# A change to a kernel

A Trainium2 kernel in raw Bass. Each change is traced through the code before it is run; then its result is given, and at the end why.

## The inputs

The reference program's inputs, by name, type and shape:

~~~text
L0_attn_x: float32 [8, 512, 128]
L0_attn_ln_g: float32 [128]
L0_attn_ln_b: float32 [128]
L0_attn_w_xproj: float32 [128, 192]
L0_attn_w_dt: float32 [64, 128]
L0_attn_b_dt: float32 [128]
L0_attn_A_log: float32 [128, 64]
L0_attn_D_ssm: float32 [128]
L0_attn_w_ssm_out: float32 [128, 128]
L0_attn_wq: float32 [128, 128]
L0_attn_wk: float32 [128, 32]
L0_attn_wv: float32 [128, 32]
L0_attn_wo: float32 [128, 128]
L0_attn_rel_bias: float32 [65, 16]
L0_attn_w_wm: float32 [128, 128]
L0_attn_b_wm: float32 [128]
L0_attn_episodic: float32 [1, 512, 16]
L0_attn_w_dc1: float32 [16, 64]
L0_attn_b_dc1: float32 [64]
L0_attn_w_dc2: float32 [64, 128]
L0_attn_b_dc2: float32 [128]
L0_attn_w_imp: float32 [128, 1]
L0_attn_b_imp: float32 [1]
L0_attn_w_conv: float32 [128, 4]
L0_attn_b_conv: float32 [128]
L0_ffn_kernel: float32 [128, 128]
L0_ffn_bias: float32 [128]
L0_ffn_a: float32 [128, 16]
L0_ffn_b: float32 [16, 128]
~~~

## The kernel

This version passes the check below. Parts that the changes do not touch are left out, as marked.

~~~python
from contextlib import ExitStack
import concourse.bass as bass
from concourse import mybir
F32 = mybir.dt.float32
BF16 = mybir.dt.bfloat16
ALU = mybir.AluOpType
ACT = mybir.ActivationFunctionType
AX = mybir.AxisListType
NB = 8
L = 512
D = 128
NT = L // 128
H, KVH, HD = 16, 4, 8
REP = H // KVH
W = 32
NBLK = L // W
# ... lines 17 to 24 left out
EPS = 1e-5
# ... lines 26 to 30 left out
RW_ATTN, RW_SSM, RW_CONV, RW_MEM, MEM_MIX = 0.2, 0.45, 0.15, 0.2, 0.3
ROUND = 12582912.0
RELPAD = 160
PRE = {n: i for i, n in enumerate(["xaT", "xnT", "dtpre", "v", "B", "C", "q", "k"])}
MEM = {n: i for i, n in enumerate(["es0", "pt0", "conv", "es1", "es2", "pt1", "es3", "pt2", "pt3"])}
TAIL = {n: i for i, n in enumerate(["proj", "back", "zT", "ffn"])}
N_PRE, N_MEM, N_TAIL = len(PRE), len(MEM), len(TAIL)
JOB_AT = {13: ("t", "back"), 15: ("p", "xaT"), 17: ("p", "xnT"), 19: ("p", "dtpre"), 21: ("p", "v"),
          23: ("t", "zT"), 26: ("t", "ffn"), 30: ("m", "es0"), 34: ("p", "B"), 35: ("p", "C"), 37: ("m", "pt0"),
          40: ("m", "conv"), 43: ("m", "es1"), 47: ("m", "es2"), 51: ("m", "pt1"), 53: ("m", "es3"),
          57: ("m", "pt2"), 59: ("m", "pt3"), 60: ("p", "q"), 62: ("p", "k")}
EMPTY_LAG = 0
LAST_PROJECT = {60: (0, 1), 61: (2, 3), 62: (4, 5)}
# ... lines 44 to 62 stand in the diff
    return SCORES_AT.get(s - lag)
def memory_tile_at(s, lag):
# ... lines 65 to 71 stand in the diff
POOL_Q = 3
def on_pool(s):
    return s % 4 == 3 or s % 8 == 5
def products(s, pool):
# ... lines 76 to 78 left out
UNIT_PAIRS = UNITS // 2
N_PARTS_DMA = 9
SP = {n: i + 1 for i, n in enumerate(
    ["abs", "relu", "exp", "sum", "less", "ln", "lost", "log1p", "dt", "u", "hi", "r", "mid", "lo"])}
# ... lines 83 to 89 stand in the diff
def hybrid_block_kernel(nc, x, ln_g, ln_b, w_xproj, w_dt, b_dt, A_log, D_ssm, w_ssm_out, wq, wk, wv,
                        wo, rel_bias, w_wm, b_wm, episodic, w_dc1, b_dc1, w_dc2, b_dc2, w_conv,
                        b_conv, ffn_w, ffn_bias, ffn_a, ffn_b, rel_dram, out):
    ctx = ExitStack()
    with ctx:
        def sb(name, shape, dt=F32):
            return ctx.enter_context(nc.sbuf_tensor(name, shape, dt))
        def sem(name):
            return ctx.enter_context(nc.semaphore(name))
        bank = [ctx.enter_context(nc.psum_tensor(f"bank{i}", [128, 512], F32)) for i in range(8)]
        uP, yP, sP, ptP, jobP = bank[0:4], bank[4], bank[5], bank[6], bank[7]
# ... lines 101 to 107 stand in the diff
        w_B2 = sb("w_B2", [D, 2, NS])
        w_C2 = sb("w_C2", [D, 2, NS])
        w_dt_s = sb("w_dt_s", [DTR, D])
        wq_s = sb("wq_s", [D, H * HD])
# ... lines 112 to 140 left out
        fa = sb("fa", [D, RANK])
        faT = sb("faT", [RANK, D])
        fb = sb("fb", [RANK, D])
        bias_row = sb("bias_row", [1, D])
# ... lines 145 to 153 stand in the diff
        xaT = [sb(f"xaT{p}", [D, LP]) for p in range(2)]
        xnT = sb("xnT", [D, L])
        B2 = [sb(f"B2_{p}", [128, L]) for p in range(2)]
        C2 = [sb(f"C2_{p}", [128, L]) for p in range(2)]
        sp_e, sp_r = (t[:, :, :].rearrange("p t d -> p (t d)") for t in (xn, xa))
# ... lines 159 to 173 left out
        q4 = sb("q4", [128, NBLK, REP, W])
        k4 = sb("k4", [128, KVH, LP])
        vw = sb("vw", [3 * W, NBLK, KVH, HD])
# ... lines 177 to 186 left out
        ao_q = sb("ao_q", [128, NBLK, KVH * HD])
# ... lines 188 to 197 left out
        fT = sb("fT", [D, L])
        x1 = sb("x1", [128, NT, D])
        outb = sb("outb", [128, NT, D])
        st2 = sb("st2", [128, NT, 6])
# ... lines 202 to 207 stand in the diff
        w_first, w_in = sem("w_first"), sem("w_in")
        a_in = sem("a_in")
        rel_out, bias_in = sem("rel_out"), sem("bias_in")
        bias_done = sem("bias_done")
        pool_zeros = sem("pool_zeros")
        w_scaled = sem("w_scaled")
        const_ready = sem("const_ready")
        pt_clean = sem("pt_clean")
        init = sem("init")
        u_ready = sem("u_ready")
        exp_done, dbx_done, scan_done = sem("exp_done"), sem("dbx_done"), sem("scan_done")
        prod_done, red_done, y_evac = sem("prod_done"), sem("red_done"), sem("y_evac")
        s_ready, s_max = sem("s_ready"), sem("s_max")
# ... lines 221 to 227 stand in the diff
        parts_in, v_in = sem("parts_in"), sem("v_in")
        rows_out = sem("rows_out")
        wide_in = [sem(f"wide_in{c}") for c in range(SLOTS)]
        urows_out, uodd_out, gbx_done = sem("urows_out"), sem("uodd_out"), sem("gbx_done")
        uwide_in = [sem(f"uwide_in{c}") for c in range(U_SLOTS)]
        uodd_in = [sem(f"uodd_in{c}") for c in range(2)]
        head_tables = sem("head_tables")
        delta_weight = sem("delta_weight")
        m_max, m_exp, m_inv, m_diag = sem("m_max"), sem("m_exp"), sem("m_inv"), sem("m_diag")
        out_ready, out_done = sem("out_ready"), sem("out_done")
        COUNT = {"p": N_PRE, "m": N_MEM, "t": N_TAIL}
        INDEX = {"p": PRE, "m": MEM, "t": TAIL}
        def wait(eng, s, value):
            if isinstance(value, int) and value <= 0:
                return
            eng.wait_ge(s, value)
# ... lines 244 to 264 left out
        def first(B):
            return isinstance(B, int) and B == 0
        def last(B):
            return isinstance(B, int) and B == NB - 1
        INIT = {n: i + 1 for i, n in enumerate(
# ... lines 270 to 273 left out
        N_FIRST_DMA, N_W_DMA, N_WO_DMA = 13, 14, 16
        def softplus_step(eng, B, name):
            steps = {"lost": (sp_t, sp_t, sp_e, ALU.subtract),
                     "log1p": (sp_l, sp_l, sp_t, ALU.subtract),
                     "dt": (dtv, sp_l, sp_r, ALU.add),
                     "u": (uv, dtv, xnT, ALU.mult)}
# ... lines 280 to 295 left out
        def _(sp):
            def x_load(B, tile, landed):
                src = x[B] if isinstance(B, int) else x[bass.ds(B, 1)].rearrange("a l d -> (a l) d")
                sp.dma_start(tile[:, :, :], src.rearrange("(t p) d -> p t d", p=128)).then_inc(landed, 16)
            x_load(0, x_sb, x_in)
            n = 0
            for dst, src in ((g_col, column(ln_g)), (b_col, column(ln_b)), (w_dti[:, :], w_xproj[:, 0:DTR]),
# ... lines 303 to 306 left out
                sp.dma_start(dst, src).then_inc(w_first, 16)
# ... lines 308 to 318 left out
            def widen_u(B, p, m):
# ... lines 320 to 323 left out
                for j in range(2):
                    row = p * 64 + 4 * m + j
                    src = bass.AP(flat.tensor, flat.offset + row * L, [[0, 64], [2 * L, 2], [1, L]])
                    sp.dma_start(uwide[m % U_SLOTS][64 * j:64 * j + 64, :, :], src).then_inc(uwide_in[m % U_SLOTS], 16)
            def widen_odd(B, p, m):
# ... lines 329 to 332 left out
                for j in range(2):
                    row = p * 64 + 32 + 8 * m + 2 + j
                    src = bass.AP(flat.tensor, flat.offset + row * L, [[0, 64], [4 * L, 2], [1, L]])
                    sp.dma_start(uodd[m % 2][64 * j:64 * j + 64, :, :], src).then_inc(uodd_in[m % 2], 16)
            def widen(B, p, m):
# ... lines 338 to 340 left out
                flat = dt_rows.rearrange("a d t -> (a d t)")
                for j in range(2):
                    row = p * D + 64 * (m % 2) + 2 * (m // 2) + j
# ... lines 344 to 351 stand in the diff
                    elif not last(B):
                        widen(B + 1, 1 - p, m + SLOTS - UNIT_PAIRS)
                    if m % 4 == 3:
                        if m // 4 + U_SLOTS < GROUPS // 2:
                            widen_u(B, p, m // 4 + U_SLOTS)
                        elif not last(B):
                            widen_u(B + 1, 1 - p, m // 4 + U_SLOTS - GROUPS // 2)
                    if m % 8 == 7:
                        if m // 8 + 2 < 4:
                            widen_odd(B, p, m // 8 + 2)
                        elif not last(B):
# ... lines 363 to 365 left out
                    if m == ROWS_AT["residual"]:
                        x_load(B, x1, xres_in)
                    if m in VALUE_DMA_AT and not first(B):
                        window_values(B, VALUE_DMA_AT[m])
                    if not last(B):
# ... lines 371 to 374 left out
            def load_weights():
                n = 0
                for dst, src in ((bconv_col, column(b_conv)), (bwm_col, column(b_wm)), (bdc2_col, column(b_dc2)),
# ... lines 378 to 383 left out
                    sp.dma_start(dst, src).then_inc(w_in, 16)
                    n += 1
                assert n == N_W_DMA
            def load_output_weights():
                sp.wait_ge(wo_clean, 1)
                for c in range(4):
# ... lines 390 to 396 stand in the diff
                    sp.wait_ge(const_ready, 3)
                else:
                    wait(sp, u_ready, B * N_VEC + 3)
                for j, m in (divmod(n, 4) for n in which):
                    blocks = [n for n in range(NBLK) if 0 <= n - 1 + j < NBLK and (n - 1 + j) % 4 == m]
# ... lines 402 to 409 left out
            def bias_back():
                sp.wait_ge(rel_out, 16)
                flat = rel_dram.rearrange("h q k -> (h q k)")
                for r in range(REP):
                    src = bass.AP(flat.tensor, flat.offset + r * W * RELPAD + W,
                                  [[RELPAD - 1, W], [REP * W * RELPAD, KVH], [1, 3 * W]])
                    sp.dma_start(bias3[r * W:(r + 1) * W, 1, :, :], src).then_inc(bias_in, 16)
            def front(B, p):
# ... lines 418 to 428 left out
                for at in VALUE_DMA_AT.values():
                    window_values(B, at)
                load_output_weights()
            def store(B, p):
                wait(sp, out_ready, B + 1)
                dst = out[B] if isinstance(B, int) else out[bass.ds(B, 1)].rearrange("a l d -> (a l) d")
# ... lines 435 to 438 left out
        def _(act):
            def decay_rates():
# ... lines 441 to 446 left out
                act.wait_ge(init, INIT["A_e"])
                nc.scalar.activation(A_rep[:, :], A_rep[:, :], ACT.Copy, scale=-1.0).then_inc(init, 1)
                nc.scalar.activation(relpad[:, W:W + 2 * W + 1], bank[3][0:H, 0:2 * W + 1], ACT.Copy,
# ... lines 450 to 456 stand in the diff
                    act.wait_ge(init, INIT["hid"])
                    nc.scalar.activation(hidT, jobP[0:64, :], ACT.Gelu, bias=bdc1_col[:, :]).then_inc(init, 1)
                if s == 2:
# ... lines 460 to 462 left out
                    nc.scalar.activation(decTs[:, :], decT, ACT.Copy, scale=float(D) ** -0.5).then_inc(init, 1)
                if s == 3:
                    act.wait_ge(init, INIT["dec_t"])
                    nc.scalar.activation(dec_m[:, :, :].rearrange("p c d -> p (c d)"), jobP[:, :], ACT.Copy,
                                         scale=RW_MEM * MEM_MIX).then_inc(init, 1)
                    nc.scalar.activation(wf_abs[:, :], wf[:, :], ACT.Abs).then_inc(init, 1)
                if s == 5:
                    act.wait_ge(init, INIT["w_bc"])
                    nc.scalar.activation(wsc[:, 0:1], jobP[:, 0:1], ACT.Copy).then_inc(init, 1)
                if s == 6:
# ... lines 473 to 479 stand in the diff
                ins.then_inc(ln_step, 1)
            def normalise2(B):
                wait(act, l2_step, B * N_L2 + L2["nb"])
                wait(act, out_done, B * 16 + 1)
                for t in range(NT):
                    ins = nc.scalar.activation(z[:, t, :], x1[:, t, :], ACT.Identity, bias=nbz[:, t:t + 1],
                                               scale=rz[:, t:t + 1])
                ins.then_inc(l2_step, 1)
# ... lines 488 to 494 stand in the diff
                    ins = nc.scalar.activation(q4[:, :, r, :], job[:, :].rearrange("p (n q) -> p n q", q=W), ACT.Copy,
                                               scale=q_mask[:, r:r + 1])
                return ins
            def key_copies(half, job):
                for g in (2 * half, 2 * half + 1):
                    ins = nc.scalar.activation(k4[32 * g:32 * g + 32, g, HALO:HALO + L], job[32 * g:32 * g + 32, :],
                                               ACT.Copy)
# ... lines 502 to 505 left out
            def pre_job(name, B, p, front=False):
# ... lines 507 to 511 left out
                if name == "xaT":
                    ins = nc.scalar.activation(xaT[p][:, HALO:HALO + L], job[:, :], ACT.Copy)
                elif name == "xnT":
                    ins = nc.scalar.activation(xnT[:, :], job[:, :], ACT.Identity, bias=b_col, scale=g_col)
                elif name in "BC":
                    ins = nc.scalar.activation((B2 if name == "B" else C2)[p][:, :], job[:, :], ACT.Copy)
# ... lines 518 to 526 left out
                elif name == "v":
                    wait(act, v_in, B * 16 * N_V_DMA)
                    ins = nc.scalar.activation(v_tok[:, :, :, :].rearrange("p t g h -> p (t g) h"),
                                               job[:, 0:128].rearrange("p (a h) -> p a h", h=HD), ACT.Copy)
# ... lines 531 to 534 left out
            def softplus_exp(B):
                wait(act, sp_step, B * N_SP + SP["relu"])
                nc.scalar.activation(sp_e[:, :], sp_e[:, :], ACT.Exp, scale=-1.0).then_inc(sp_step, 1)
# ... lines 538 to 540 left out
                nc.scalar.activation(sp_t[:, :], sp_t[:, :], ACT.Copy, bias=-1.0).then_inc(sp_step, 1)
# ... lines 542 to 544 left out
            def high_parts(B):
                wait(act, parts_in, B * 16 * N_PARTS_DMA)
                wait(act, sp_step, B * N_SP + SP["u"])
                nc.scalar.activation(parts[:, 0, :], uv[:, :], ACT.Copy).then_inc(sp_step, 1)
            def mid_parts(B):
                wait(act, sp_step, B * N_SP + SP["r"])
                nc.scalar.activation(parts[:, 1, :], res[:, :], ACT.Copy).then_inc(sp_step, 1)
            def front(B, p):
                ln_apply(B)
                scale_xn(B)
                act.wait_ge(const_ready, 1)
                for name in PRE:
                    if name == "dtpre":
                        decay_rates()
                    if name == "B":
                        softplus_exp(B)
# ... lines 561 to 572 left out
            def unit_exp(B, s):
# ... lines 574 to 580 left out
                nc.scalar.activation(to, wide[m % SLOTS][:, s % 2, :], ACT.Exp,
                                     scale=A_rep[:, g:g + 1]).then_inc(exp_done, 1)
            def y_copy(B):
                wait(act, red_done, (B + 1) * GROUPS)
                nc.scalar.activation(yT[:, :], yP[:, :], ACT.Copy).then_inc(y_evac, 1)
            def probabilities(B, k, half):
                if half == 0:
                    wait(act, s_max, B * NBLK + k + 1)
                    wait(act, pt_ready, B * NBLK + k - 1)
                    wait(act, p_inv, B * NBLK + k - 3)
                for g in (2 * half, 2 * half + 1):
                    ins = nc.scalar.activation(prob[:, k % 2, g, :], s_sb[:, k % 2, g, :], ACT.Exp,
                                               bias=nmax[:, k % 2, g:g + 1], scale=-1.0,
# ... lines 594 to 596 left out
            def probT_copy(B, k):
                wait(act, pt_ready, B * NBLK + k + 1)
                wait(act, pv_ready, B * NBLK + k)
                nc.scalar.activation(probT[:, :, :].rearrange("p g t -> p (g t)"), ptP[0:3 * W, :], ACT.Copy) \
                    .then_inc(pt_evac, 1)
            def raw_copy(B, k):
                wait(act, pv_ready, B * NBLK + k + 1)
                wait(act, turned, B * NBLK + k - 1)
                nc.scalar.activation(ao_raw[:, k % 2, :], ptP[:, 0:128], ACT.Copy).then_inc(raw_evac, 1)
            def heads_copy(B):
                wait(act, heads_ready, B + 2)
                nc.scalar.activation(aoT[:, :, :, :].rearrange("p c r q -> p (c r q)"), ptP[:, :], ACT.Copy,
                                     scale=RW_ATTN).then_inc(heads_evac, 1)
# ... lines 610 to 618 left out
            def mem_diag(B, t):
                wait(act, m_inv, B * NT + t + 1)
                nc.scalar.activation(mdiag[:, t % 2, :], ident[:, :], ACT.Copy, scale=minv[:, t:t + 1]).then_inc(m_diag, 1)
            def memT_copy(B, t):
# ... lines 623 to 625 left out
                nc.scalar.activation(mprobT[:, :, t * 128:(t + 1) * 128],
                                     jobP[:, :].rearrange("p (c t) -> p c t", c=4), ACT.Copy).then_inc(done["m"], 1)
# ... lines 628 to 632 left out
            def conv_tanh(B):
                nc.scalar.activation(cv_a[:, :], cv_v[:, :], ACT.Tanh, scale=0.5).then_inc(cv_step, 1)
# ... lines 635 to 637 left out
            def zT_copy(B):
                wait_job(act, "t", B, "zT")
                nc.scalar.activation(zT[:, :], jobP[:, :], ACT.Copy).then_inc(done["t"], 1)
            def empty_job(fam, name, B, p):
                if fam == "p":
                    if not last(B):
                        pre_job(name, B + 1, 1 - p)
                elif name == "zT":
                    if not first(B):
                        zT_copy(B - 1)
                elif name == "conv":
# ... lines 649 to 655 stand in the diff
                    elif not last(B):
                        unit_exp(B + 1, s + AHEAD - UNITS)
                    if first(B):
                        setup_step(s - SETUP_AT)
                    else:
                        if s == 0:
                            heads_copy(B - 1)
                        if s == AT["y_copy"]:
                            y_copy(B - 1)
                        if s == AT["proj_copy"]:
                            proj_copy(B - 1)
                        if s == AT["normalise2"]:
                            normalise2(B - 1)
                    for half in range(2):
                        k = block_at(s, EXP_LAG[half])
                        if k is not None:
                            probabilities(B, k, half)
                    k = block_at(s, PT_COPY_LAG)
                    if k is not None:
                        probT_copy(B, k)
                    k = block_at(s, RAW_COPY_LAG)
                    if k is not None:
                        raw_copy(B, k)
                    t = memory_tile_at(s, M_EXP_LAG)
                    if t is not None:
                        mem_exp(B, t)
                    t = memory_tile_at(s, M_DIAG_LAG)
                    if t is not None:
# ... lines 684 to 687 left out
                    if fam == "p" and name in "qk" and not last(B):
                        second_half(name, B + 1)
                    if s == AT["tanh"]:
                        conv_tanh(B)
                    if not last(B):
                        if s == AT["ln_apply"]:
                            ln_apply(B + 1)
                        if s == AT["scale_xn"]:
                            scale_xn(B + 1)
                        if s == AT["softplus_exp"]:
                            softplus_exp(B + 1)
                        if s == AT["softplus_logs"]:
                            softplus_logs(B + 1)
                        if s == AT["high"]:
                            high_parts(B + 1)
                        if s == AT["mid"]:
                            mid_parts(B + 1)
            def tail(B, p):
# ... lines 706 to 708 left out
                normalise2(B)
# ... lines 710 to 712 left out
        def _(pe):
            mm = nc.tensor.matmul
            def transposes(srcs, rows, step, job=jobP):
                for c, src in enumerate(srcs):
                    ins = nc.tensor.transpose(job[0:rows, c * step:(c + 1) * step], src, ident[:, :])
# ... lines 718 to 720 left out
            pe.wait_ge(a_in, 16 * 3)
            nc.tensor.transpose(bank[2][:, 0:D], alog2[:, :, :].rearrange("p j n -> p (j n)"), ident[:, :]).then_inc(init, 1)
            nc.tensor.transpose(bank[3][0:H, 0:2 * W + 1], rel_raw[:, :], ident[0:2 * W + 1, 0:2 * W + 1]).then_inc(init, 1)
            pe.wait_ge(w_first, 16 * N_FIRST_DMA)
# ... lines 725 to 731 stand in the diff
                    pe.wait_ge(init, INIT["epi_c"])
                    mm(jobP[0:64, :], w_dc1_s[:, :], epiT, start=True, stop=True).then_inc(init, 1)
                if s == 2:
                    pe.wait_ge(init, INIT["gelu"])
# ... lines 736 to 747 left out
                    nc.tensor.transpose(jobP[0:RANK, 0:D], fa[:, :], ident[:, :]).then_inc(init, 1)
                if s == 7:
                    pe.wait_ge(init, INIT["fa_c"])
                    mm(jobP[:, 0:D], faT[:, :], fb[:, :], start=True, stop=True).then_inc(init, 1)
# ... lines 752 to 757 stand in the diff
                    f, b, n = before[0]
                    wait(pe, done[f], job_count(f, b, n))
            def filled(ins, fam, B, name):
                ins.then_inc(ready[fam], 1)
                before[0] = (fam, B, name)
            def pre_job(name, B, p, front=False):
# ... lines 764 to 768 left out
                if name == "xaT":
                    wait(pe, ln_step, B * N_LN + LN["xa"])
                    ins = transposes([xa[:, t, :] for t in range(NT)], 128, 128, job)
                elif name == "xnT":
                    wait(pe, ln_step, B * N_LN + LN["xn"])
                    ins = transposes([xn[:, t, :] for t in range(NT)], 128, 128, job)
# ... lines 775 to 821 left out
            def scores(B, p, k):
                if k == 0:
                    wait(pe, done["p"], job_count("p", B, "k"))
                wait(pe, s_max, B * NBLK + k)
                wait(pe, ao_norm, B * NBLK + max(0, k - TURN_AHEAD))
                mm(sP[:, 0:KVH * 3 * W], q4[:, k, :, :].rearrange("p r q -> p (r q)"), k4[:, :, k * W:k * W + 3 * W],
                   start=True, stop=True).then_inc(s_ready, 1)
            def prob_transposes(B, k):
                wait(pe, p_exp, B * NBLK + k + 1)
                wait(pe, raw_evac, B * NBLK + k)
# ... lines 832 to 836 left out
            def values(B, p, k):
                if k == 0:
                    wait(pe, v_in, (B + 1) * 16 * N_V_DMA)
                wait(pe, pt_evac, B * NBLK + k + 1)
                for g in range(KVH):
                    ins = mm(ptP[32 * g:32 * g + HD, 0:128], vw[:, k, g, :], probT[:, g, :], start=True, stop=True)
                ins.then_inc(pv_ready, 1)
            def turn(B, k):
                wait(pe, raw_evac, B * NBLK + k + 1)
                wait(pe, ao_norm, B * NBLK + k)
                nc.tensor.transpose(sP[:, KVH * 3 * W:], ao_raw[:, k % 2, :], ident[:, :]).then_inc(turned, 1)
            def heads(B):
                wait(pe, ao_norm, (B + 1) * NBLK)
                transposes([ao_q[:, 4 * a:4 * a + 4, :].rearrange("p k c -> p (k c)") for a in range(4)], 128, 128, ptP) \
                    .then_inc(heads_ready, 1)
            def conv_tap(B, p, tap):
# ... lines 853 to 897 left out
            def ffn_begin(B):
                fill("t", B, "ffn")
# ... lines 900 to 902 left out
            def tail_job(name, B, p):
                if name != "ffn":
# ... lines 905 to 908 left out
                elif name == "zT":
                    wait(pe, l2_step, B * N_L2 + L2["z"])
# ... lines 911 to 914 left out
            def body(B, p):
                before[0] = ("p", B, "k")
                for s in range(UNITS):
                    if s + AHEAD < UNITS:
                        unit_u(B, p, s + AHEAD)
                    elif not last(B):
# ... lines 921 to 923 left out
                    else:
                        if s == AT["reduce"]:
                            reduce_group(B - 1, GROUPS - 1)
                        if 0 <= s - AT["project"] < N_PROJ:
                            project(B - 1, 1 - p, s - AT["project"])
                    if s >= AT["reduce"] + 4 and (s - AT["reduce"]) % 4 == 0:
                        reduce_group(B, (s - AT["reduce"]) // 4 - 1)
# ... lines 931 to 945 stand in the diff
                        if s == JOB_SLOT["conv"] - 1 + tap // 2:
                            conv_tap(B, p, tap)
                    fam, name = JOB_AT.get(s, ("", ""))
                    if s == AT["ffn"] and not first(B):
# ... lines 950 to 952 left out
                    if fam == "p" and not last(B):
# ... lines 954 to 956 left out
                    if last(B):
                        for n in LAST_PROJECT.get(s, ()):
                            project(B, p, n)
            def tail(B, p):
# ... lines 961 to 967 left out
                tail_job("ffn", B, p)
            run_batches(pe, front, body, tail)
        @block.vector
        def _(dve):
            v = nc.vector
            dve.sem_inc(out_done, 1)
            def first_tables():
# ... lines 975 to 977 left out
                v.tensor_scalar(w_dtiT[:, :], bank[0][0:DTR, 0:D], 1.0, None, ALU.mult).then_inc(delta_weight, 1)
                v.tensor_reduce(q_mask[:, :], ident[:, :].rearrange("p (g r h) -> p r g h", g=KVH, r=REP), AX.XY,
                                ALU.add).then_inc(head_tables, 1)
                v.tensor_scalar(wk_rep[:, :].rearrange("p (g r h) -> p g r h", g=KVH, r=REP),
                                wk_s[:, :].rearrange("p (g h) -> p g h", g=KVH).unsqueeze(2)
                                .to_broadcast([D, KVH, REP, HD]), 1.0, None, ALU.mult).then_inc(head_tables, 1)
                dve.wait_ge(head_tables, 1)
                v.tensor_scalar(q_mask[:, :], q_mask[:, :], -float(HD) ** -0.5, None, ALU.mult).then_inc(head_tables, 1)
                dve.wait_ge(delta_weight, 3)
                v.tensor_scalar(w_delta[:, :], bank[1][:, 0:D], 1.0, None, ALU.mult).then_inc(delta_weight, 1)
            def finish_bias():
                dve.wait_ge(bias_in, 16 * REP)
                for row in (0, 2):
                    v.tensor_scalar(bias3[:, row, :, W * (row == 0):3 * W - W * (row == 2)],
                                    bias3[:, 1, :, W * (row == 0):3 * W - W * (row == 2)], 1.0, None, ALU.mult)
                v.memset(bias3[:, 0, :, 0:W], -MASKED)
# ... lines 994 to 1000 stand in the diff
                    v.tensor_scalar(bwm_s[:, :], bwm_col, RW_MEM, None, ALU.mult)
                    for k in range(TAPS):
                        ins = v.tensor_scalar(convdiag[:, k, :], ident[:, :], wconv_s[:, k:k + 1], None, ALU.mult)
                    ins.then_inc(w_scaled, 1)
                    dve.wait_ge(w_scaled, 2)
                    v.scalar_tensor_tensor(w_x[:, :], w_ssm[:, :], dssm_col, w_x[:, :], ALU.mult, ALU.add).then_inc(w_scaled, 1)
# ... lines 1007 to 1012 left out
                if s == 5:
                    dve.wait_ge(init, INIT["w_c"])
                    v.reciprocal(wsc[:, 3:4], wsc[:, 0:1]).then_inc(init, 1)
                    dve.wait_ge(init, INIT["w_r"])
                    v.tensor_scalar(wsc[:, 1:2], wsc[:, 3:4], 7.0, None, ALU.mult)
                    v.tensor_scalar(wsc[:, 2:3], wsc[:, 0:1], 1.0 / 7.0, None, ALU.mult).then_inc(init, 1)
                    dve.wait_ge(init, INIT["w_s"])
                    v.tensor_scalar(wf_abs[:, :], wf[:, :], wsc[:, 1:2], ROUND, ALU.mult, ALU.add).then_inc(init, 1)
# ... lines 1021 to 1023 left out
                    v.tensor_scalar(wf_abs[:, :], wf_abs[:, :], -8.0, wsc[:, 2:3], ALU.max, ALU.mult).then_inc(init, 1)
                if s == 7:
                    dve.wait_ge(init, INIT["ab"])
                    v.tensor_tensor(W2[:, :], wf_abs[:, :], jobP[:, 0:D], ALU.add).then_inc(init, 1)
            def ln_stats(B):
                wait(dve, x_in, B * 16 + 16)
                for t in range(NT):
                    ins = v.bn_stats(st[:, t, :], x_sb[:, t, :])
                ins.then_inc(ln_step, 1)
            def ln_stats_there(B):
                dve.wait_ge(ln_step, B * N_LN + LN["stats"])
            def ln_aggr(B):
# ... lines 1036 to 1064 stand in the diff
                part_step(v, B, "r")
                part_step(v, B, "lo")
            def unit_input(B, p, s):
                if s == 0:
# ... lines 1069 to 1073 left out
                v.tensor_tensor(uP[s % 4][:, :], uP[s % 4][:, :], B2[p][:, :], ALU.mult).then_inc(dbx_done, 1)
            def unit_scan(B, s):
# ... lines 1076 to 1082 left out
                    kept, into = decay[:, q, :], uP[q]
                wait(dve, prod_done, B * PAIRS + s // 2 - 3)
                v.tensor_tensor_scan(hst[:, s % 8, :], kept, into[:, :], 0.0, ALU.mult,
                                     ALU.add).then_inc(scan_done, 1)
# ... lines 1087 to 1094 stand in the diff
                    ins = v.tensor_tensor_reduce(s_sb[:, k % 2, g, :], sP[:, g * 3 * W:(g + 1) * 3 * W],
                                                 bias3[:, row, g, :], 1.0, BIG, ALU.add, ALU.min,
                                                 nmax[:, k % 2, g:g + 1])
                ins.then_inc(s_max, 1)
            def inverse_sums(B, k):
                wait(dve, p_exp, B * NBLK + k + 1)
                v.reciprocal(pinv[:, k % 4, :], psum_r[:, k % 4, :]).then_inc(p_inv, 1)
            def output_norm(B, k):
                wait(dve, turned, B * NBLK + k + 1)
                wait(dve, p_inv, B * NBLK + k + 1)
                wait(dve, heads_ready, B)
                v.tensor_tensor(ao_q[:, k, :].rearrange("p (g h) -> p g h", h=HD),
                                sP[:, KVH * 3 * W:].rearrange("p (g c) -> p g c", c=W)[:, :, 0:HD],
                                pinv[:, k % 4, :].unsqueeze(2).to_broadcast([128, KVH, HD]), ALU.mult).then_inc(ao_norm, 1)
# ... lines 1109 to 1111 left out
            def mem_inv(B, t):
                wait(dve, m_exp, B * NT + t + 1)
                v.reciprocal(minv[:, t:t + 1], msum[:, t:t + 1]).then_inc(m_inv, 1)
            def conv_gate(B):
                wait(dve, cv_step, B * N_CV + CV["tanh"])
                wait(dve, ready["t"], B * N_TAIL - N_TAIL + 1)
                v.scalar_tensor_tensor(cv_a[:, :], jobP[:, :], bconv_col, cv_a[:, :], ALU.add, ALU.mult).then_inc(cv_step, 1)
                wait(dve, cv_step, B * N_CV + CV["cs"])
                dve.sem_inc(done["m"], 1)
            def residual(B):
                wait_job(dve, "t", B, "back")
                wait(dve, xres_in, B * 16 + 16)
                v.tensor_tensor(x1[:, :, :], jobP[:, :].rearrange("p (t d) -> p t d", t=NT), x1[:, :, :], ALU.add) \
                    .then_inc(l2_step, 1)
                dve.wait_ge(l2_step, B * N_L2 + L2["x1"])
                dve.sem_inc(done["t"], 1)
                for t in range(NT):
                    ins = v.bn_stats(st2[:, t, :], x1[:, t, :])
                ins.then_inc(l2_step, 1)
            def stats2_there(B):
                dve.wait_ge(l2_step, B * N_L2 + L2["stats"])
            def aggr2(B):
# ... lines 1134 to 1145 stand in the diff
                    .then_inc(out_ready, 1)
                dve.wait_ge(out_ready, B + 1)
                dve.sem_inc(done["t"], 1)
            def body(B, p):
                for s in range(UNITS):
                    if s == AT["ln_aggr"] and not last(B):
                        ln_stats_there(B + 1)
                    k = block_at(s, BIAS_LAG)
                    if k is not None:
                        scores_there(B, k)
                    if s == AT["aggr2"] and not first(B):
# ... lines 1157 to 1166 left out
                    k = block_at(s, BIAS_LAG)
                    if k is not None:
                        bias_and_max(B, k)
                    k = block_at(s, INV_LAG)
                    if k is not None:
                        inverse_sums(B, k)
                    k = block_at(s, NORM_LAG)
                    if k is not None:
                        output_norm(B, k)
                    t = memory_tile_at(s, M_MAX_LAG)
                    if t is not None:
                        mem_max(B, t)
                    t = memory_tile_at(s, M_INV_LAG)
                    if t is not None:
                        mem_inv(B, t)
                    if s == AT["gate"]:
                        conv_gate(B)
                    if not first(B):
                        if s == AT["residual"]:
# ... lines 1186 to 1194 stand in the diff
                        if s == AT["ln_stats"]:
# ... lines 1196 to 1218 stand in the diff
            g.affine_select(out=ident[:, :], in_=ident[:, :], compare_op=ALU.not_equal, fill=1.0, base=0,
                            pattern=[[-1, 128]], channel_multiplier=1).then_inc(const_ready, 1)
            def other_constants():
                g.memset(k4[:, :, :], 0.0).then_inc(const_ready, 1)
# ... lines 1223 to 1229 left out
                turn = 2
                pool.wait_ge(pool_zeros, turn)
                for part in range(3):
# ... lines 1233 to 1236 left out
                    turn += 1
                    pool.wait_ge(pool_zeros, turn)
                for j in range(2):
                    rows = sel_red[64 * j:64 * j + 64, :, :]
                    ins = g.affine_select(out=rows, in_=rows, compare_op=ALU.not_equal, fill=1.0, base=-j,
                                          pattern=[[-2, GROUPS], [1, 32]], channel_multiplier=0)
                    if j == 0:
                        ins.then_inc(pool_zeros, 1)
# ... lines 1245 to 1255 stand in the diff
            def pair_product(B, p, m):
                wait(pool, scan_done, B * UNITS + 2 * m + 2)
                if m % 2 == 0:
                    wait(pool, red_done, B * GROUPS + m // 2 - 1)
                g.tensor_tensor(prod[:, 2 * (m % 4):2 * (m % 4) + 2, :], hst[:, 2 * (m % 4):2 * (m % 4) + 2, :],
                                C2[p][:, :].unsqueeze(1).to_broadcast([128, 2, L]), ALU.mult).then_inc(prod_done, 1)
            def pool_input(B, p, s):
                i, q = divmod(s, 4)
                if s == 3:
                    wait(pool, done["p"], job_count("p", B, "B"))
                if q == POOL_Q and i % 2 == 0:
                    wait(pool, uwide_in[(i // 2) % U_SLOTS], (B * (GROUPS // 2 // U_SLOTS) + i // 2 // U_SLOTS + 1) * 32)
                if q != POOL_Q and i % 4 == 1:
# ... lines 1269 to 1276 stand in the diff
                        pair_product(B, p, s // 2)
                    for ahead in (4, 5, 6):
                        t = s + ahead
                        if s % 2 == 1 and (t == s + 6 and t % 4 == 3 or t == s + 4 and t % 8 == 5):
                            if t < UNITS:
                                pool_input(B, p, t)
                            elif not last(B):
                                pool_input(B + 1, 1 - p, t - UNITS)
                    if not first(B):
# ... lines 1286 to 1293 stand in the diff
                        for name in ("r", "lo"):
                            if s == AT[name]:
                                part_step(g, B + 1, name)
# ... lines 1297 to 1320 left out
~~~

## The check

Each version is built for the chip and then run in the instruction-level simulator with its race detector on. The run must end, and the outputs must be finite and agree with the reference within bounds. A version can fail by a data race, a semaphore race, a deadlock, NaN or inf, wrong values, a read of memory that it has not written, or a refusal by the build. The simulator fills memory that was never written with NaN and refuses most reads of bytes that still belong to an earlier tile.

## Change 1, to the kernel above

~~~diff
--- before.py
+++ after.py
@@ -44,19 +44,19 @@
 JOB_SLOT = {name: s for s, (_, name) in JOB_AT.items()}
 AT = {
     "reduce": 3, "y_copy": 5, "project": 1, "proj_copy": 12, "residual": 14, "aggr2": 16, "root2": 17,
-    "shift2": 20, "normalise2": 21, "ffn": 25, "output": 29,
-    "ln_stats": 1, "ln_aggr": 3, "ln_vars": 4, "ln_root": 7, "ln_shift": 10, "ln_apply": 12, "scale_xn": 13, "softplus_exp": 20,
+    "normalise2": 20, "ffn": 25, "output": 29,
+    "ln_stats": 3, "ln_aggr": 4, "ln_root": 5, "ln_apply": 13, "scale_xn": 14, "softplus_exp": 20,
     "softplus_logs": 21, "lost": 22, "log1p": 23, "dt": 24, "u": 25, "high": 28, "r": 30,
     "mid": 33, "lo": 35,
     "tanh": 40, "gate": 42,
 }
 SETUP_AT = 5
 ROWS_AT = {"store": 15, "residual": 21, "rows": 14}
-VALUE_DMA_AT = {3: (0, 1, 2, 3, 4, 5), 4: (6, 7, 8), 5: (9, 10, 11)}
+VALUE_DMA_AT = {1: (0, 1, 2, 3, 4, 5), 2: (6, 7, 8), 3: (9, 10, 11)}
 PART_DMA_AT = {16: 0, 18: 1, 20: 2}
 M_MAX_LAG, M_EXP_LAG, M_INV_LAG, M_DIAG_LAG = 2, 3, 4, 5
 SCORES_AT = {6 + 3 * k: k for k in range(NBLK)}
-BIAS_LAG, EXP_LAG, INV_LAG, PT_LAG, PT_COPY_LAG, PV_LAG, RAW_COPY_LAG, TURN_LAG, NORM_LAG = 2, (3, 4), 8, 6, 6, 8, 8, 10, 11
+BIAS_LAG, EXP_LAG, INV_LAG, PT_LAG, PT_COPY_LAG, PV_LAG, RAW_COPY_LAG, TURN_LAG, NORM_LAG = 2, (3, 4), 8, 6, 6, 8, 8, 9, 10
 TURN_AHEAD = 3
 AHEAD = 2
 def block_at(s, lag):
@@ -65,7 +65,7 @@
     fam, name = JOB_AT.get(s - lag, ("", ""))
     return int(name[2]) if name[:2] == "es" else None
 LN = {n: i + 1 for i, n in enumerate(
-    ["stats", "aggr", "t", "inv", "ratio", "s", "r", "nb", "xa", "xn"])}
+    ["stats", "aggr", "ve", "nm", "r", "nb", "vr", "vrr", "ve2", "r2", "xa", "xn"])}
 N_LN = len(LN)
 SLOTS = 4
 U_SLOTS = 2
@@ -83,7 +83,7 @@
 N_SP = len(SP)
 CV = {n: i + 1 for i, n in enumerate(["v", "tanh", "cs"])}
 N_CV = len(CV)
-L2 = {n: i + 1 for i, n in enumerate(["x1", "stats", "aggr", "t", "r", "nb", "z"])}
+L2 = {n: i + 1 for i, n in enumerate(["x1", "stats", "aggr", "ve", "nm", "r", "nb", "z"])}
 N_L2 = len(L2)
 N_PROJ = 3 + 4 + REP
 N_V_DMA = 12
@@ -101,7 +101,9 @@
         ident = sb("ident", [128, 128])
         sel_bc = sb("sel_bc", [96, GROUPS, 2, NS], BF16)
         sel_red = sb("sel_red", [128, GROUPS, 32])
-        mhalf = sb("mhalf", [128, 2 * NT])
+        mhalf = sb("mhalf", [128, NT])
+        mone = sb("mone", [128, NT])
+        eps_t = sb("eps_t", [128, NT])
         w_dti = sb("w_dti", [D, DTR])
         w_dtiT = sb("w_dtiT", [DTR, D])
         w_delta = sb("w_delta", [D, D])
@@ -145,9 +147,11 @@
         x_sb = sb("x_sb", [128, NT, D])
         st = sb("st", [128, NT, 6])
         mv = sb("mv", [128, NT, 2])
-        vv = sb("vv", [128, 2 * NT])
-        vi = sb("vi", [128, NT])
-        rr = sb("rr", [128, 2 * NT])
+        ve = sb("ve", [128, NT])
+        rr = sb("rr", [128, NT])
+        vr = sb("vr", [128, NT])
+        rr2 = sb("rr2", [128, NT])
+        nm = sb("nm", [128, NT])
         nb = sb("nb", [128, NT])
         xa = sb("xa", [128, NT, D])
         xn = sb("xn", [128, NT, D])
@@ -202,6 +206,7 @@
         mv2 = sb("mv2", [128, NT, 2])
         vz = sb("vz", [128, NT])
         rz = sb("rz", [128, NT])
+        nmz = sb("nmz", [128, NT])
         nbz = sb("nbz", [128, NT])
         zT, z = fT, outb
         x_in, xres_in = sem("x_in"), sem("xres_in")
@@ -221,7 +226,7 @@
         p_exp, p_inv = sem("p_exp"), sem("p_inv")
         pt_ready, pt_evac, pv_ready, raw_evac = sem("pt_ready"), sem("pt_evac"), sem("pv_ready"), sem("raw_evac")
         turned, ao_norm, heads_ready, heads_evac = sem("turned"), sem("ao_norm"), sem("heads_ready"), sem("heads_evac")
-        wo_clean = sem("wo_clean")
+        wo_clean, wo_in = sem("wo_clean"), sem("wo_in")
         ready = {f: sem(f"{f}_job_ready") for f in "pmt"}
         done = {f: sem(f"{f}_job_done") for f in "pmt"}
         ln_step, sp_step, cv_step, l2_step = sem("ln_step"), sem("sp_step"), sem("cv_step"), sem("l2_step")
@@ -344,8 +349,6 @@
                     src = bass.AP(flat.tensor, flat.offset + row * L, [[0, 64], [32 * L, 2], [1, L]])
                     sp.dma_start(wide[m % SLOTS][64 * j:64 * j + 64, :, :], src).then_inc(wide_in[m % SLOTS], 16)
             def body(B, p):
-                if not last(B):
-                    x_load(B + 1, x_sb, x_in)
                 for m in range(UNIT_PAIRS):
                     if m + SLOTS < UNIT_PAIRS:
                         widen(B, p, m + SLOTS)
@@ -390,7 +393,7 @@
                     for g in range(KVH):
                         sp.dma_start(wo4[32 * c + g * HD:32 * c + g * HD + HD, c, :, :],
                                      wo[g * REP * HD:(g + 1) * REP * HD, :].rearrange("(r h) e -> h r e", r=REP)) \
-                            .then_inc(w_in, 16)
+                            .then_inc(wo_in, 16)
             def window_values(B, which):
                 wait(sp, done["p"], job_count("p", B, "v"))
                 if first(B):
@@ -450,7 +453,7 @@
                                      scale=-1.0).then_inc(init, 1)
             def setup_step(s):
                 if s == 0:
-                    act.wait_ge(w_in, 16 * (N_W_DMA + N_WO_DMA))
+                    act.wait_ge(w_in, 16 * N_W_DMA)
                     act.wait_ge(init, INIT["epi_t"])
                     nc.scalar.activation(epiT, jobP[0:CD, :], ACT.Copy).then_inc(init, 1)
                 if s == 1:
@@ -473,7 +476,7 @@
                     act.wait_ge(init, INIT["fa_t"])
                     nc.scalar.activation(faT[:, :], jobP[0:RANK, 0:D], ACT.Copy).then_inc(init, 1)
             def ln_apply(B):
-                wait(act, ln_step, B * N_LN + LN["nb"])
+                wait(act, ln_step, B * N_LN + LN["r2"])
                 for t in range(NT):
                     ins = nc.scalar.activation(xa[:, t, :], x_sb[:, t, :], ACT.Identity, bias=nb[:, t:t + 1],
                                                scale=rr[:, t:t + 1])
@@ -488,7 +491,7 @@
             def scale_xn(B):
                 wait(act, ln_step, B * N_LN + LN["xa"])
                 for t in range(NT):
-                    ins = nc.scalar.activation(xn[:, t, :], xa[:, t, :], ACT.Copy, scale=rr[:, NT + t:NT + t + 1])
+                    ins = nc.scalar.activation(xn[:, t, :], xa[:, t, :], ACT.Copy, scale=rr2[:, t:t + 1])
                 ins.then_inc(ln_step, 1)
             def query_copies(half, job):
                 for r in (2 * half, 2 * half + 1):
@@ -649,7 +652,12 @@
                     conv_bias(B)
                 elif name[:2] == "pt":
                     memT_copy(B, int(name[2]))
+            def x_load(B):
+                src = x[B] if isinstance(B, int) else x[bass.ds(B, 1)].rearrange("a l d -> (a l) d")
+                act.dma_start(x_sb[:, :, :], src.rearrange("(t p) d -> p t d", p=128)).then_inc(x_in, 16)
             def body(B, p):
+                if not last(B):
+                    x_load(B + 1)
                 for s in range(UNITS):
                     if s + AHEAD < UNITS:
                         unit_exp(B, s + AHEAD)
@@ -725,7 +733,7 @@
             nc.tensor.transpose(bank[0][0:DTR, 0:D], w_dti[:, :], ident[:, :]).then_inc(delta_weight, 1)
             def setup_step(s):
                 if s == 0:
-                    pe.wait_ge(w_in, 16 * (N_W_DMA + N_WO_DMA))
+                    pe.wait_ge(w_in, 16 * N_W_DMA)
                     wait(pe, done["p"], job_count("p", 0, "v"))
                     transposes([epi[:, c, :] for c in range(4)], CD, 128).then_inc(init, 1)
                 if s == 1:
@@ -752,6 +760,7 @@
                 if s == 8:
                     pe.wait_ge(init, INIT["W2"])
                     pe.wait_ge(w_scaled, 4)
+                    pe.wait_ge(wo_in, 16 * N_WO_DMA)
             before = [None]
             def fill(fam, B, name):
                 if before[0] is not None:
@@ -931,15 +940,15 @@
                     k = block_at(s, 0)
                     if k is not None:
                         scores(B, p, k)
+                    k = block_at(s, TURN_LAG)
+                    if k is not None:
+                        turn(B, k)
                     k = block_at(s, PT_LAG)
                     if k is not None:
                         prob_transposes(B, k)
                     k = block_at(s, PV_LAG)
                     if k is not None:
                         values(B, p, k)
-                    k = block_at(s, TURN_LAG)
-                    if k is not None:
-                        turn(B, k)
                     if s == UNITS - 1:
                         heads(B)
                     for tap in range(TAPS):
@@ -994,7 +1003,7 @@
                 v.memset(bias3[:, 2, :, 2 * W:3 * W], -MASKED).then_inc(bias_done, 1)
             def setup_step(s):
                 if s == 1:
-                    dve.wait_ge(w_in, 16 * (N_W_DMA + N_WO_DMA))
+                    dve.wait_ge(w_in, 16 * N_W_DMA)
                     v.tensor_scalar(w_ssm[:, :], w_ssm[:, :], RW_SSM, None, ALU.mult).then_inc(w_scaled, 1)
                     v.scalar_tensor_tensor(w_x[:, :], w_x[:, :], RW_MEM, ident[:, :], ALU.mult, ALU.add).then_inc(w_scaled, 1)
                     v.tensor_scalar(cs_id[:, :], ident[:, :], 0.5 * RW_CONV, None, ALU.mult)
@@ -1036,29 +1045,12 @@
                 for t in range(NT):
                     ins = v.bn_aggr(mv[:, t, :], st[:, t, :])
                 ins.then_inc(ln_step, 1)
-            def ln_vars(B, n):
-                wait(dve, ln_step, B * N_LN + LN["aggr"] + n)
-                if n == 0:
-                    ins = v.tensor_scalar(vv[:, 0:NT], mv[:, :, 1], EPS, None, ALU.add)
-                if n == 1:
-                    ins = v.reciprocal(vi[:, :], vv[:, 0:NT])
-                if n == 2:
-                    ins = v.tensor_tensor(vi[:, :], mv[:, :, 1], vi[:, :], ALU.mult)
-                if n == 3:
-                    ins = v.tensor_scalar(vv[:, NT:2 * NT], vi[:, :], EPS, None, ALU.add)
-                ins.then_inc(ln_step, 1)
-            def ln_shift(B):
-                wait(dve, ln_step, B * N_LN + LN["r"])
-                v.scalar_tensor_tensor(nb[:, :], mv[:, :, 0], -1.0, rr[:, 0:NT], ALU.mult, ALU.mult).then_inc(ln_step, 1)
             def front(B, p):
                 v.memset(wo4[:, :, :, :], 0.0).then_inc(wo_clean, 1)
                 v.memset(ptP[:, :], 0.0).then_inc(pt_clean, 1)
                 ln_stats(B)
                 ln_stats_there(B)
                 ln_aggr(B)
-                for n in range(4):
-                    ln_vars(B, n)
-                ln_shift(B)
                 first_tables()
                 for name in ("lost", "log1p", "dt", "u"):
                     softplus_step(v, B, name)
@@ -1087,8 +1079,6 @@
             def scores_there(B, k):
                 wait(dve, s_ready, B * NBLK + k + 1)
                 wait(dve, p_exp, B * NBLK + k - 1)
-                if k >= TURN_AHEAD:
-                    wait(dve, turned, B * NBLK + k - TURN_AHEAD + 1)
             def bias_and_max(B, k):
                 row = 0 if k == 0 else 2 if k == NBLK - 1 else 1
                 for g in range(KVH):
@@ -1134,12 +1124,6 @@
                 for t in range(NT):
                     ins = v.bn_aggr(mv2[:, t, :], st2[:, t, :])
                 ins.then_inc(l2_step, 1)
-            def vars2(B):
-                wait(dve, l2_step, B * N_L2 + L2["aggr"])
-                v.tensor_scalar(vz[:, :], mv2[:, :, 1], EPS, None, ALU.add).then_inc(l2_step, 1)
-            def shift2(B):
-                wait(dve, l2_step, B * N_L2 + L2["r"])
-                v.scalar_tensor_tensor(nbz[:, :], mv2[:, :, 0], -1.0, rz[:, :], ALU.mult, ALU.mult).then_inc(l2_step, 1)
             def output(B):
                 wait_job(dve, "t", B, "ffn")
                 v.tensor_tensor(outb[:, :, :], jobP[:, :].rearrange("p (t d) -> p t d", t=NT), x1[:, :, :], ALU.add) \
@@ -1186,9 +1170,6 @@
                             residual(B - 1)
                         if s == AT["aggr2"]:
                             aggr2(B - 1)
-                            vars2(B - 1)
-                        if s == AT["shift2"]:
-                            shift2(B - 1)
                         if s == AT["output"]:
                             output(B - 1)
                     if not last(B):
@@ -1196,23 +1177,19 @@
                             ln_stats(B + 1)
                         if s == AT["ln_aggr"]:
                             ln_aggr(B + 1)
-                        if 0 <= s - AT["ln_vars"] < 4:
-                            ln_vars(B + 1, s - AT["ln_vars"])
-                        if s == AT["ln_shift"]:
-                            ln_shift(B + 1)
                 unit_scan(B, UNITS - 1)
             def tail(B, p):
                 residual(B)
                 stats2_there(B)
                 aggr2(B)
-                vars2(B)
-                shift2(B)
                 output(B)
             run_batches(dve, front, body, tail)
         @block.gpsimd
         def _(pool):
             g = nc.gpsimd
+            g.memset(eps_t[:, :], EPS)
             g.memset(mhalf[:, :], -0.5)
+            g.memset(mone[:, :], -1.0)
             g.memset(relpad[:, :], -MASKED)
             g.memset(ident[:, :], 0.0).then_inc(pool_zeros, 1)
             pool.wait_ge(pool_zeros, 1)
@@ -1245,11 +1222,16 @@
                         turn += 1
                         pool.wait_ge(pool_zeros, turn)
                 ins.then_inc(const_ready, 1)
-            def ln_roots(B):
-                wait(pool, ln_step, B * N_LN + LN["s"])
-                g.tensor_tensor(rr[:, :], vv[:, :], mhalf[:, :], ALU.pow).then_inc(ln_step, 1)
+            def ln_root_step(B, n):
+                o, a, b, op = ((ve, mv[:, :, 1], eps_t, ALU.add), (nm, mv[:, :, 0], mone, ALU.mult),
+                               (rr, ve[:, :], mhalf, ALU.pow), (nb, nm[:, :], rr, ALU.mult),
+                               (vr, mv[:, :, 1], rr, ALU.mult), (vr, vr[:, :], rr, ALU.mult),
+                               (vr, vr[:, :], eps_t, ALU.add), (rr2, vr[:, :], mhalf, ALU.pow))[n]
+                wait(pool, ln_step, B * N_LN + LN["aggr"] + n)
+                g.tensor_tensor(o[:, :], a, b[:, :], op).then_inc(ln_step, 1)
             def front(B, p):
-                ln_roots(B)
+                for n in range(8):
+                    ln_root_step(B, n)
                 other_constants()
                 pool.wait_ge(const_ready, 3)
                 pool_input(B, p, 3)
@@ -1269,8 +1251,10 @@
                     wait(pool, uodd_in[(i // 4) % 2], (B * 2 + i // 8 + 1) * 32)
                 g.tensor_tensor(pool_slot(s), pool_slot(s), B2[p][:, :], ALU.mult).then_inc(gbx_done, 1)
             def root2(B):
-                wait(pool, l2_step, B * N_L2 + L2["t"])
-                g.tensor_tensor(rz[:, :], vz[:, :], mhalf[:, 0:NT], ALU.pow).then_inc(l2_step, 1)
+                for n, (o, a, b, op) in enumerate(((vz, mv2[:, :, 1], eps_t, ALU.add), (nmz, mv2[:, :, 0], mone, ALU.mult),
+                                                   (rz, vz[:, :], mhalf, ALU.pow), (nbz, nmz[:, :], rz, ALU.mult))):
+                    wait(pool, l2_step, B * N_L2 + L2["aggr"] + n)
+                    g.tensor_tensor(o[:, :], a, b[:, :], op).then_inc(l2_step, 1)
             def body(B, p):
                 for s in range(UNITS):
                     if s % 2 == 1:
@@ -1286,8 +1270,9 @@
                         if s == AT["root2"]:
                             root2(B - 1)
                     if not last(B):
-                        if s == AT["ln_root"]:
-                            ln_roots(B + 1)
+                        if 0 <= s - AT["ln_root"] < 4:
+                            ln_root_step(B + 1, 2 * (s - AT["ln_root"]))
+                            ln_root_step(B + 1, 2 * (s - AT["ln_root"]) + 1)
                         for name in ("lost", "log1p", "dt", "u"):
                             if s == AT[name]:
                                 softplus_step(g, B + 1, name)
~~~

### Trace

1. The hunks, in order.
- `AT`: `shift2`, `ln_vars`, `ln_shift` go. `normalise2` 20, `ln_stats` 3, `ln_aggr` 4, `ln_root` 5, `ln_apply` 13, `scale_xn` 14. `VALUE_DMA_AT` keys become 1, 2, 3. `TURN_LAG` 10→9, `NORM_LAG` 11→10 (bank `sP`).
- `LN` has 12 names and `L2` has 8 (`ln_step`, `l2_step`).
- New tiles `mone`, `eps_t`, `ve`, `vr`, `rr2`, `nm`, `nmz`. `mhalf` and `rr` shrink to `[128, NT]`.
- New semaphore `wo_in`.
- The `x_load(B + 1, x_sb, x_in)` leaves the SP body.
- The `wo4` DMAs increment `wo_in`.
- ACT, PE and DVE setup waits on `w_in` drop to `16 * N_W_DMA`.
- `ln_apply` waits on `LN["r2"]`; `scale_xn` reads `rr2`.
- ACT issues `x_load(B + 1)` at the top of its body.
- PE waits on `wo_in` at setup step 8.
- PE issues `turn` before `prob_transposes` and `values`.
- DVE loses `ln_vars`, `ln_shift`, `vars2`, `shift2`, and the `turned` wait in `scores_there`.
- Pool memsets `eps_t` and `mone`, and gains `ln_root_step` and a four-step `root2`.

2. Do the `ln_step` counts agree? Per batch: stats 1, aggr 2, eight Pool steps 3 to 10, `xa` 11, `xn` 12, so `N_LN` = 12. Step n waits `LN["aggr"] + n` = 2 + n, the value left by step n−1. `ln_apply` waits `LN["r2"]` = 10. Each increment comes after a wait on the preceding value, so the chain has one order. In body B the Pool steps fall at s = 5, 6, 7, 8, two each, covering n = 0 to 7.

3. `l2_step`: x1 1, stats 2, aggr 3, four Pool steps 4 to 7, `z` 8. `normalise2` waits `L2["nb"]` = 7, the `nbz` step. `N_L2` = 8 matches.

4. Values. `rr = (var+eps)^-0.5`, `nb = -mean*rr`, `vr = var*rr*rr` = var/(var+eps), `rr2 = (vr+eps)^-0.5`. The removed code formed `var * 1/(var+eps) + EPS` and took the same power, so the results differ by rounding only. All operands are fp32 `[128, 4]` in SBUF, which GpSimd can reach.

5. Are `eps_t` and `mone` written before the first read? The memsets precede `g.memset(ident...).then_inc(pool_zeros, 1)` and `pool.wait_ge(pool_zeros, 1)`. The Trainium skill's "GPSIMD Engine Reference" says that each core serves its own 16 partitions in order and that the hazard concerns partitions written by another core. Writer and reader use the same partitions here, and the wait stands between them.

6. The moved `x_sb` load. Readers of `x_sb` for batch B are `ln_stats(B)` on DVE and `ln_apply(B)` on ACT. `scale_xn(B)` waits `LN["xa"]` on ACT, which is incremented on the last `ln_apply` activation, and that follows the stats through the chain. `scale_xn(B)` runs in `front` for B = 0, or at s = 14 of body B−1, so ACT has seen `xa` before `x_load(B + 1)`. For `x_in`, load B+1 is issued after `ln_stats(B)` passed `B * 16 + 16`, so one DMA is in flight at a time. The wait on `LN["xa"]` closes this.

7. `w_in` now counts only the 14 DMAs of `load_weights`, 224 in full. `wo_in` reaches 16 × 16 = 256 from `range(4)` × `KVH`. PE waits for it at s = 5 + 8 = 13 of body 0. The lines that read `wo4` are left out.

8. Bank `sP` (bank 5) in the new schedule. PE writes it in `scores` (columns 0:384) at s = 6 + 3k and in `turn` (columns 384:512) at s = 15 + 3k. DVE reads it in `bias_and_max` at s = 8 + 3k and `output_norm` at s = 16 + 3k. All use 128 partitions. So `turn(k)` shares slot 15 + 3k with `scores(k+3)` and is issued directly after it. For k = 0: `scores(3)` and `turn(0)` at s = 15, `output_norm(0)` at 16, `bias_and_max(3)` at 17.

9. Can `output_norm(k)` overlap `scores(k+3)`? It waits `turned ≥ k+1`. The Trainium skill's "PSUM — Partial Sum Buffer" states that matmuls start and complete in program order, so `scores(k+3)` is complete when `turn(k)` increments. The next writer `scores(k+4)` waits `ao_norm ≥ k+4−3` = k+1. Both sides are ordered.

10. The removed wait: can `bias_and_max(j)` overlap `turn(j−3)`? `scores_there(j)` now waits only `s_ready ≥ j+1` and `p_exp`, and `turn(j−3)` is issued after `scores(j)`. On DVE `output_norm(j−3)` stands at s = 16 + 3(j−3) = 7 + 3j, one slot before `scores_there(j)` at 8 + 3j, and holds `wait(dve, turned, B * NBLK + k + 1)` with k = j−3. That is the same value, j−2, as the removed wait. For j = 3: s = 16 before 17, value 1. For j = 9: 34 before 35, value 7. For j = 15: 52 before 53, value 13. The wait in `output_norm` replaces it.

11. Can `turn(k)` overlap `bias_and_max(k+2)` (s = 14 + 3k)? `scores(k+3)` precedes it on PE and waits `s_max ≥ k+3`, which covers k ≤ 12. For k = 13 (s = 54), 14 (57), 15 (60) no `scores` precedes. `turn(13)` must follow `bias_and_max(15)` at s = 53. It waits `raw_evac ≥ 14` and `ao_norm ≥ 13`. `ao_norm` 13 comes from `output_norm(12)` at s = 52, before slot 53 on DVE, so it says nothing about `bias_and_max(15)`. Under the old lag `output_norm(12)` stood at s = 17 + 36 = 53, after `bias_and_max(15)` in that slot.

12. Does `raw_evac ≥ 14` cover it? `raw_copy(13)` runs on ACT at s = 14 + 39 = 53. It waits `pv_ready ≥ 14` and `turned ≥ 12`. Earlier ACT waits on `s_max` come in `probabilities(k, 0)` at s = 9 + 3k: k = 14 at s = 51 (`s_max ≥ 15`), and k = 15 only at s = 54, after `raw_copy(13)`. PE's last printed `s_max` wait is `scores(15)` at s = 51, value 15. `values(13)` at s = 53 waits `pt_evac ≥ 14`, from `probT_copy(13)` at s = 51. None reaches `s_max` = 16.

13. Could another chain carry DVE's slot-53 progress to PE before `turn(13)`? Within s = 54 PE first runs `unit_u(56)`. Its waits are left out, as is the position of the scans in the DVE slot. `reduce_group` falls at s = 51 and 55, not 54. The job `es3` at s = 53 waits in `fill` for `pt1` of s = 51, emptied by ACT. On the printed lines nothing orders the write of `turn(13)` to bank 5 with the four reads of `bias_and_max(15)`. Disjoint columns do not help: the same PSUM page says two engines on one bank × quadrant collide at different addresses too. `turn(14)` waits `ao_norm ≥ 14` from s = 55 and is covered.

14. Remaining places. `turn(k)` needs `raw_copy(k)` at ACT s = 14 + 3k, fed by `values(k)` at PE s = 14 + 3k, both earlier slots. `output_norm(k)` needs `p_inv` from s = 14 + 3k. No cycle forms. `window_values` moves two pairs earlier behind its unchanged waits. SBUF grows by under 200 bytes per partition.

15. Weighing. Counts, values and the `x_sb` reload close. One pair stays open: PE `turn(13)` at s = 54 against DVE `bias_and_max(15)` at s = 53 in bank 5, first in batch 0. The unprinted waits of `unit_u` are the only place that might order them. The forecast is a PSUM bank conflict reported as a data race.

Verdict before the run: it fails with a data race (chance of passing: 27 in 100).

### Result

The version failed with a data race.

~~~text
PsumBankConflict: PSUM bank conflict (core 0): PE WRITE(bank5) and the earlier DVE READ(bank5) both use PSUM bank 5, partitions 0-31, and nothing orders them: the earlier instruction is DVE instruction #298 and engine PE is only synchronized with DVE instructions through #291.
Prior Instruction I-6720 : DVE TENSOR_TENSOR_REDUCE_ADD_MIN out=[dt.float32@s_sb_set+672:[[768, 128], [1, 96]], dt.float32@nmax_set+7:[[8, 128], [1, 1]]] in=[dt.float32@bank5_set+288:[[512, 128], [1, 96]], dt.float32@bias3_set+1056:[[1152, 128], [1, 96]], 300000000000000000000000000000000000000, 1] isa_opcode=174 verify=True op_name=TENSOR_TENSOR_REDUCE_ADD_MIN rd1_en=True subdim=0 shape=CustomDveShape.TTSS imm2=0.0 row=1 perf_max=0 stateful=False 
Current Instruction I-3944 :  PE Matmult wait:S[ao_norm]>=13 out=[dt.float32@bank5_set+384:[[512, 128], [1, 128]]] in=[dt.float32@ident_set:[[128, 128], [1, 128]], dt.float32@ao_raw_set+128:[[256, 128], [1, 128]]] start_tensor_calc=True stop_tensor_calc=True is_transpose=True tile_size=(128, 128) tile_position=(0, 0)  update:S[turned]++1
~~~

## Trying a fix

Step 11 found it: `ao_norm>=13` and `ao_raw_set+128` mark `turn(13)`; `s_sb_set+672`, `nmax_set+7` and `bias3_set+1056` mark `bias_and_max(15)`, g = 3, DVE #298, beyond #291. `NORM_LAG` 10 exposed it. `turn` must wait on `s_max`, capped at `NBLK`; `scores` already covers earlier blocks.

~~~diff
--- before.py
+++ after.py
@@ -852,4 +852,5 @@
                 ins.then_inc(pv_ready, 1)
             def turn(B, k):
+                wait(pe, s_max, B * NBLK + min(k + TURN_AHEAD, NBLK))
                 wait(pe, raw_evac, B * NBLK + k + 1)
                 wait(pe, ao_norm, B * NBLK + k)
~~~

`turn(13)` now waits for `s_max` 16 of batch 0, which the last read of `bias_and_max(15)` increments. That read needs `scores(15)` from s = 51 and earlier probabilities, so no printed cycle forms. For k up to 12 the value equals what `scores(k+3)` already awaited. The main risk is a second fault behind this one, in the moved `x_sb` load or the earlier `window_values`. A pass is likely. Chance of passing: 80 in 100.

The patched version passed the check.

The pass confirms that waiting on `s_max` orders `turn(13)` after `bias_and_max(15)`, and that no second fault shows in this check; the patched version was not run on a chip. The patch cures the fault. For every other k the wait asks for a value that PE's earlier waits already imply, so it gives up only the overlap of that pair. The printed code shows no other place to mend.

## Why change 1 failed

The rule is in the Trainium skill's "PSUM — Partial Sum Buffer": two engines must be ordered per bank and quadrant, even at disjoint columns.

Before the change `wait(pe, ao_norm, B * NBLK + k)` gave that order for `turn(13)`, because `output_norm(12)` shared slot 53 with `bias_and_max(15)` and came after it.

On a chip, an overlap in time raises `PSUM_COLLISION` (status 1004) and can give the reader wrong data, by that page (not run).

The trace in hindsight. Steps 11 to 13 decided it; their slots and values recount correctly.

Step 2 is false in "Each increment comes after a wait on the preceding value": `ln_stats` waits only on `x_in` (`B * 16 + 16`) before it increments `ln_step`. The patched version keeps those lines and passed the check.

Step 13 left the unprinted waits of `unit_u` open; the message settles that they do not order the pair. Step 15 overstates in calling them the only place that might: the waits of ACT's `unit_exp`, which runs before `raw_copy(13)` at s = 53, are left out too. In step 7, "s = 5 + 8 = 13" rests on PE's left-out call of `setup_step`; only ACT's `s - SETUP_AT` is printed.

To carry over. When lags of a software pipeline that shares one PSUM bank are shifted, recompute each engine's accesses against every other engine's accesses to the same quadrants of that bank, reads and writes alike. Do so above all for the last blocks, where the neighbouring instruction whose wait gave the order no longer exists. Check too whether an order came only from two DVE steps sharing a slot.
